# A change to a kernel

A Trainium2 kernel in raw Bass. Each change is traced through the code before it is run; then its result is given, and at the end why.

## The inputs

From the reference program:

~~~python
kernel_name = 'mk_adaln_d2_jaxref_r8_7bc368'
~~~

The reference program's inputs, by name, type and shape:

~~~text
L0_attn_hidden_states: float32 [1, 2048, 128]
L0_attn_q_w: float32 [1024, 128]
L0_attn_k_w: float32 [256, 128]
L0_attn_v_w: float32 [256, 128]
L0_attn_o_w: float32 [128, 1024]
L0_attn_dw_r: float32 [128, 1, 7]
L0_attn_pw_r: float32 [128, 128]
L0_attn_dw_i: float32 [128, 1, 7]
L0_attn_pw_i: float32 [128, 128]
L0_attn_gate_w: float32 [128, 128]
L0_attn_alpha_raw: float32 [1]
L0_ffn_w1_w: float32 [512, 128]
L0_ffn_w1_s: float32 [512]
L0_ffn_w2_w: float32 [512, 128]
L0_ffn_w2_s: float32 [512]
L0_ffn_h1_w: float32 [512, 512]
L0_ffn_h1_s: float32 [512]
L0_ffn_h2_w: float32 [512, 512]
L0_ffn_h2_s: float32 [512]
L0_ffn_w3_w: float32 [128, 512]
L0_ffn_w3_s: float32 [128]
L0_c: float32 [1, 128]
L0_wmod: float32 [128, 768]
L1_attn_qkv_w: float32 [384, 128]
L1_attn_qkv_b: float32 [384]
L1_attn_fc_w: float32 [128, 128]
L1_attn_fc_b: float32 [128]
L1_ffn_rw1: float32 [128, 512]
L1_ffn_rb1: float32 [512]
L1_ffn_rw2: float32 [512, 8]
L1_ffn_rb2: float32 [8]
L1_ffn_W1: float32 [8, 128, 512]
L1_ffn_b1: float32 [8, 512]
L1_ffn_W2: float32 [8, 512, 128]
L1_ffn_b2: float32 [8, 128]
L1_c: float32 [1, 128]
L1_wmod: float32 [128, 768]
~~~

## The kernel

This version passes the check below. Parts that the changes do not touch are left out, as marked.

~~~python
from collections import namedtuple
from contextlib import ExitStack
import numpy as np
import concourse.bass as bass
from concourse import mybir
F32 = mybir.dt.float32
F32R = mybir.dt.float32r
BF16 = mybir.dt.bfloat16
I32 = mybir.dt.int32
ALU = mybir.AluOpType
ACT = mybir.ActivationFunctionType
AX = mybir.AxisListType.X
P = 128
TOK = 2048
NT = TOK // P
TB = TOK // 512
# ... lines 17 to 23 left out
FF = 512
FB = FF // P
# ... lines 26 to 32 left out
CONSTS = [("ident", 128), ("before", 64), ("ones", 128), ("lo_q", 1), ("lo_k", 1), ("one_rows", 1)]
MODS = [("c", 2), ("wmod0", 768), ("wmod1", 768), ("dft", 4 * M), ("idft", 128), ("mask_row", 128),
        ("mask_col", 512)]
SPECTRAL = [("qw", 1024), ("kw", 256), ("vw", 256), ("ow", 1024), ("dw_r", KS), ("dw_i", KS), ("pw_r", 128),
            ("pw_i", 128), ("gate_w", 128), ("alpha", 1)]
FFN = [("w1", 512), ("w2", 512), ("h1", 2048), ("h2", 2048), ("w3", 512), ("s1", 4), ("s2", 4), ("hs1", 4),
# ... lines 39 to 41 left out
MOE = [("rw1", 512), ("rb1", 4), ("rw2", 32), ("rb2", 8), ("ew1", EXP * FF), ("eb1", EXP * FB),
       ("ew2", EXP * FF), ("eb2", 128)]
ROUTER = [("rw1", 512), ("rb1", 4), ("rw2", 32), ("rb2", 8), ("eb2", 128), ("eb1", EXP * FB)]
# ... lines 45 to 49 left out
SEMS = """x_in consts_in mods_in spectral_in ffn_in attn_in moe_in sigmoids silu_ready mod_ready vec stats ln_var ln_std
ln_z zT_ready hT_ready hT_first hT_second w_first w_second weight_split af_ready ah_ready bh_ready hb_free diag_ready tables bcast_ready bcast_copied dft_ready spec_copied dc_ready qkv_ready q_copied
kv_copied g_ready conv_step gelu_ready pw_ready pw_step y_ready
mask_ready s_ready s_max s_neg s_exp s_rcp p_ready pT_ready pT_copied o_ready o_copied aT_ready low_step
yT_ready yT_copied idft_ready x1_ready u_ready t_ready ug_ready a_ready h_ready b_ready w3_ready w3_scaled
# ... lines 55 to 61 left out
def adaln_pair(nc, x_in, consts_in, mods_in, spectral_in, ffn_in, attn_in, moe_in, out):
    with ExitStack() as ctx:
        def sb(name, shape, dt=F32, where=ctx, side=None):
            return where.enter_context(nc.sbuf_tensor(name, shape, dt, side=side))
        sem = namedtuple("Semaphores", SEMS)(*[ctx.enter_context(nc.semaphore(n)) for n in SEMS])
        ps = ctx.enter_context(nc.psum_tensor("ps", [P, 8, 512], F32))
# ... lines 68 to 71 left out
        CW = sb("CW", [P, width(CONSTS)])
# ... lines 73 to 92 left out
        gb = sb("gb", [P, 5, P])
        hcol = sb("hcol", [P, 2])
        fcg = sb("fcg", [P, P])
        hs = sb("hs", [P, FB])
        ss = sb("ss", [P, FB])
# ... lines 98 to 111 left out
        with l0:
            FW = sb("FW", [P, width(FFN)], where=l0)
            spectral = ExitStack()
            with spectral:
                DW = sb("DW", [P, width(MODS)], where=spectral)
                SW = sb("SW", [P, width(SPECTRAL)], where=spectral)
# ... lines 118 to 137 left out
            w1_ = [sb(f"w1_{i}", [P, 2, FF], F32R, where=l0, side="right") for i in range(2)]
            h1_ = [sb(f"h1_{i}", [P, FB * FF], F32R, where=l0, side="right") for i in range(2)]
            h2_ = [sb(f"h2_{i}", [P, FB * FF], F32R, where=l0) for i in range(2)]
            tanh_t = sb("tanh_t", [P, 2, 512], where=l0)
            ug = sb("ug", [P, 2, 512], where=l0)
            af = sb("af", [P, 2, 512], where=l0)
            bf = sb("bf", [P, 2, 512], where=l0)
            act_a = [sb(f"act_a{i}", [P, FB, 512], F32R, where=l0) for i in range(2)]
            act_b = [sb(f"act_b{i}", [P, FB, 512], F32R, where=l0) for i in range(2)]
            act_c = sb("act_c", [P, FB, 512], where=l0)
# ... lines 148 to 151 left out
        rw1_ = [sb(f"rw1_{i}", [P, FF], F32R, side="right") for i in range(2)]
        OnT = sb("OnT", [P, 2, 512], side="right")
        zx = sb("zx", [P, NT, 2, ROW], side="right")
        rh = sb("rh", [P, 2, FB, 512], side="right")
# ... lines 156 to 179 left out
        with l2:
# ... lines 181 to 199 left out
            w = sb("w", [P, 5, 2, FF], where=l2)
            own_expert = sb("own_expert", [P, TILES, EXP], where=l2)
            b1_parts = sb("b1_parts", [P, TILES, FB, EXP], where=l2)
            b1 = sb("b1", [P, TILES, FB], where=l2)
            w1h = sb("w1h", [P, 2, FF], F32R, where=l2)
            w1l = sb("w1l", [P, 2, FF], F32R, where=l2)
# ... lines 206 to 210 left out
            eh = sb("eh", [P, 2, FB, SLOTS], where=l2)
# ... lines 212 to 220 left out
        cw, dw_, sw, fw, aw, mw = (columns(t, p) for t, p in ((CW, CONSTS), (DW, MODS), (SW, SPECTRAL), (FW, FFN),
# ... lines 222 to 229 left out
        def cols(i, size):
            return slice(i * size, (i + 1) * size) if isinstance(i, int) else bass.ts(i, size)
        def due(count):
            return not isinstance(count, int) or count > 0
# ... lines 234 to 237 left out
        turns = [("nat", k, pair) for k in range(19) for pair in range(2)] + [("rows", 0)] \
            + [("nat", k, pair) for k in range(19, LEAD) for pair in range(2)]
        for s in range(256):
# ... lines 241 to 246 left out
            if s % 16 == rows_kt and s < 240:
                turns.append(("rows", s // 16 + 1))
        turns.append(("turn", 16))
        turn_at = {t: i for i, t in enumerate(turns)}
# ... lines 251 to 253 left out
        w_in = (sem.w_in0, sem.w_in1, sem.w_in2, sem.w_in3, sem.w_in4)
        read_in = (sem.read_in0, sem.read_in1, sem.read_in2, sem.read_in3, sem.read_in4)
        added = (sem.added0, sem.added1)
        tiles_read = [(TILES + 4 - n) // 5 for n in range(5)]
        row_at, choice_at, tile_at, limit_at, base_at, lower_at = 0, 32, 34, 57, 65, 73
        w1_at = width(MOE[:4])
# ... lines 260 to 266 stand in the diff
            at = turn_at[what]
            return 2 * (at % 2) if at <= last_nat else at % 2
        first_turn, last_turn = turn_bank("turn", 15), turn_bank("turn", 16)
        z_bank, rh_bank = (2, 3, 2, 3), (4, 5, 7, 6)
        reads = [sum(t[0] != "rows" for t in turns[:i + 1]) for i in range(len(turns))]
        def turn_read(*what):
            return reads[turn_at[what]]
        def wait_turn(engine, *what):
            at = turn_at[what]
            behind = at - 2 if at <= last_nat else at - 1
            if behind >= 0:
# ... lines 278 to 284 stand in the diff
        items = [("stack", n) for n in range(20)] + [("value", u) for u in range(NT // 2)] \
            + [("stack", n) for n in range(20, len(stacks))]
        item_at = {item: i for i, item in enumerate(items)}
        def between(part_):
            total = len(items) - early
            return items[early + total * part_ // (2 * LEAD):early + total * (part_ + 1) // (2 * LEAD)]
        def item_bank(*what):
            return 4 + item_at[what] % 4
        def wait_item_bank(engine, *what):
            if item_at[what] >= 4:
                kind, n = items[item_at[what] - 4]
                if kind == "value":
                    engine.wait_ge(sem.v_copied, n + 1)
                elif n < early:
# ... lines 299 to 305 stand in the diff
            at = norm_no(k, t) - 1
            return sum(b - a + 1 for _, a, b in norms[:at]) + 2 + t - norms[at][1]
        groups = [(ri, j) for ri in range(2) for j in range(KV)]
        low_bank = (0, 1, 4, 5)
        mod_cols = modv[:, :].rearrange("p (k three) -> p k three", three=3)
        shift, gate_raw = mod_cols[:, :, 0], mod_cols[:, :, 2]
        block_ = ctx.enter_context(nc.Block())
        @block_.sync
        def _(sp):
# ... lines 315 to 318 left out
            sp.dma_start(FW[:, :], ffn_in).then_inc(sem.ffn_in, 16)
# ... lines 320 to 322 left out
            sp.dma_start(MW[:, w1_at + P:w1_at + P + EXP * FB], moe_in[:, b1_at:b1_at + EXP * FB]).then_inc(sem.moe_in, 16)
# ... lines 324 to 335 left out
            def expert_weights(i):
# ... lines 337 to 339 left out
                sp.dma_start(w[:, i % 5, :, :], experts[:, :, bass.ds(e * FF, FF)]).then_inc(w_in[i % 5], 16)
# ... lines 341 to 365 left out
        def _(pool):
# ... lines 367 to 381 left out
            pool.wait_ge(sem.vec, 19)
            pool.tensor_scalar(diag[:, 2, :], ident, gv[:, 2:3], None, ALU.mult).then_inc(sem.diag_ready, 1)
            pool.tensor_tensor(hcol[:, 0:1], gv[:, 2:3], cv[:, 2:3], ALU.mult).then_inc(sem.vec, 1)
            pool.tensor_tensor(hcol[:, 1:2], gv[:, 2:3], modv[:, 6:7], ALU.mult).then_inc(sem.vec, 1)
            pool.wait_ge(sem.vec, 21)
            pool.tensor_scalar(diag[:, 3, :], ident, hcol[:, 0:1], None, ALU.mult).then_inc(sem.diag_ready, 1)
# ... lines 388 to 399 stand in the diff
                pool.tensor_copy(Qb[:, hg, :], Qs[:, hg, cols(qb, 512)]).then_inc(sem.q_filled, 1)
            def split_max(grp):
                at = 3 * grp
                pool.wait_ge(sem.m_top, grp + 1)
                if grp:
                    pool.wait_ge(sem.bank_ready, turn_at["rows", grp - 1] + 1)
# ... lines 406 to 409 left out
                pool.tensor_tensor(m2[:, :, 4:8], m2[:, :, 0:4], mhi[:, :].bitcast(F32).rearrange("p (q g) -> p q g", g=G4),
                                   ALU.subtract).then_inc(sem.m_step, 1)
            def stack(n):
                kq, hg, tb = stacks[n]
                pool.wait_ge(sem.kq_hi, n + 1)
                pool.wait_ge(sem.kq_full, n + 1 - early)
                pool.tensor_tensor((Ks, Qs)[kq][:, hg, tb * 512:tb * 512 + 512], full[:, n % 4, :], hi[:, n % 4, :].bitcast(F32),
                                   ALU.subtract).then_inc(sem.kq_done, 1)
# ... lines 418 to 424 left out
            pool.wait_ge(sem.kq_done, early)
# ... lines 426 to 431 left out
            pool.wait_ge(sem.kq_done, len(stacks))
            pool.wait_ge(sem.bcast_copied, 2)
            pool.tensor_tensor(fcg[:, :], aw["fc"], gb[:, 2, :], ALU.mult).then_inc(sem.gains_made, 1)
            pool.wait_ge(sem.ln_z, rows_made(2, 15))
            pool.wait_ge(sem.zT_ready, TB * 2)
            for b in range(TB):
                part_z, xt = z[:, 4 * b:4 * b + 4, :], x[:, 4 * b:4 * b + 4, :]
                pool.tensor_tensor(part_z, part_z, wide(gb[:, 3, :], [P, 4, P], 1), ALU.mult).then_inc(sem.z_scaled, 1)
                pool.tensor_tensor(xt, xt, wide(gb[:, 4, :], [P, 4, P], 1), ALU.add).then_inc(sem.z_scaled, 1)
# ... lines 441 to 443 left out
                split_max(grp)
                if grp <= 12:
                    fill((grp - 1) // 4 + 1, (grp - 1) % 4)
            pool.wait_ge(sem.index_real, 1)
            for c in range(2):
                pool.tensor_copy(zx[:, :, c, P], index_f[:, row_at + NT * c:row_at + NT * c + NT]).then_inc(sem.row_made, 1)
# ... lines 450 to 456 stand in the diff
                pool.wait_ge(sem.hT_first, TB + b + 1)
                block = slice(512 * b, 512 * b + 512)
                pool.tensor_tensor(hT1[1][:, block], hT[:, block], hT1[0][:, block].bitcast(F32), ALU.subtract) \
                    .then_inc(sem.hT_second, 1)
            pool.wait_ge(sem.row_made, 4)
            pool.wait_ge(sem.buf_zero, 16 * 11)
# ... lines 463 to 476 left out
        def _(act):
# ... lines 478 to 483 left out
            def ln_std(k, t=0):
                no = norm_no(k, t)
                mine = slice(*norms[no - 1][1:])
                act.wait_ge(sem.ln_var, no)
                act.activation(sd[:, mine], ve[:, mine], ACT.Sqrt).then_inc(sem.ln_std, 1)
            def ln_out(k, b):
                act.wait_ge(sem.zT_ready, TB * (k - 1) + b + 1)
                at = turned_bank(k, b)
                act.activation(hT[:, 512 * b:512 * b + 512], bank(at), ACT.Identity,
                               bias=modv[:, 3 * k:3 * k + 1], scale=cv[:, k:k + 1]).then_inc(sem.hT_ready, 1)
                if k != 2:
                    first = (hT0 if k == 1 else hT1)[0]
                    act.activation(first[:, 512 * b:512 * b + 512], bank(at), ACT.Identity,
                                   bias=modv[:, 3 * k:3 * k + 1], scale=cv[:, k:k + 1]) \
                       .then_inc(sem.hT_first, 1)
            ln_std(0)
# ... lines 500 to 508 left out
            for n in range(4):
                act.wait_ge(sem.qkv_ready, n + 1)
                act.activation(QT[:, 2 * n:2 * n + 2, :], bank(4 + n).rearrange("p (b n) -> p b n", b=2),
                               ACT.Copy).then_inc(sem.q_copied, 1)
            act.wait_ge(sem.qkv_ready, 5)
            act.wait_ge(sem.zero_set, 2)
            for half in range(2):
                rows = slice(64 * half, 64 * half + 64)
                act.activation(Kp[rows, :, half::2, :],
                               ps[rows, 0, :].rearrange("p (j r n) -> p r j n", j=2, r=2), ACT.Copy) \
                   .then_inc(sem.kv_copied, 1)
            act.wait_ge(sem.qkv_ready, 6)
            act.activation(Vl[:, :, :], bank(1).rearrange("p (r n) -> p r n", r=2), ACT.Copy) \
# ... lines 522 to 534 left out
            for i, (ri, j) in enumerate(groups):
                act.wait_ge(sem.pT_ready, i + 1)
                act.activation(PT[:, i % 2, :], bank(2 + i % 2), ACT.Copy).then_inc(sem.pT_copied, 1)
# ... lines 538 to 540 left out
                rows = slice(64 * (j % 2), 64 * (j % 2) + 64)
                act.activation(OT[rows, 4 * (j // 2):4 * (j // 2) + 4, ri, :],
                               ps[rows, 2 + i % 2, :].rearrange("p (b n) -> p b n", b=4), ACT.Copy) \
                   .then_inc(sem.o_copied, 1)
            for ri in range(2):
                act.wait_ge(sem.conv_step, 2 * KS - 1 + ri)
                act.activation(cacc[:, ri, :, :], cacc[:, ri, :, :], ACT.Gelu).then_inc(sem.gelu_ready, 1)
            for b in range(4):
                act.wait_ge(sem.yT_ready, b + 1)
# ... lines 550 to 561 stand in the diff
                for fb in range(FB):
                    act.wait_ge(sem.u_ready, 4 * tb + fb + 1)
                    act.activation(tanh_t[:, fb % 2, :], bank(fb % 2), ACT.Tanh, scale=hs[:, fb:fb + 1]) \
# ... lines 565 to 573 stand in the diff
                    if due(4 * tb + ob - 1):
                        act.wait_ge(sem.b_ready, 4 * tb + ob - 1)
                    act.activation(bf[:, ob % 2, :], bank(4 + ob % 2), ACT.Gelu, scale=fw["hs1"][:, ob:ob + 1]) \
                       .then_inc(sem.hb_free, 1)
            def ffn_c(tb, then=None):
                for ob in range(FB):
                    if ob == 2 and then:
                        then()
                    act.wait_ge(sem.h_ready, 8 * tb + 4 + ob + 1)
# ... lines 583 to 598 stand in the diff
                ffn_c(tb)
            ffn_b(TB - 1)
            ffn_c(TB - 1, lambda: ln_std(2))
            act.activation(idle_s[:, 2:3], cw["ones"][:, 0:1], ACT.Sqrt).then_inc(sem.tables, 1)
            for b in range(3):
                ln_out(2, b)
            ln_std(2, 12)
            act.wait_ge(sem.attn_in, 16)
            def stack(n):
                kq, hg, tb = stacks[n]
# ... lines 609 to 613 left out
                if n >= early:
                    act.activation(full[:, n % 4, :], bank(item_bank("stack", n)), ACT.Identity,
                                   bias=(kb_one, aw["qb1"])[kq][:, hg:hg + 1]).then_inc(sem.kq_full, 1)
            def value_tiles(u):
# ... lines 618 to 620 left out
                act.activation(V[:, 2 * u:2 * u + 2, :].rearrange("p t (h w) -> p t h w", w=VW)[:, :, :, 0:D1],
                               bank(item_bank("value", u)).rearrange("p (t h w) -> p t h w", t=2, w=VW)[:, :, :, 0:D1],
                               ACT.Copy).then_inc(sem.v_copied, 1)
            def copy_max_rows(grp):
                act.wait_ge(sem.bank_ready, turn_at["rows", grp] + 1)
                if due(grp):
                    act.wait_ge(sem.mrow_in, 32 * grp)
                act.activation(mT[:, :], ps[0:8, turn_bank("rows", grp), :], ACT.Copy).then_inc(sem.rows_read, 1)
            def exps(s):
                if s % 16 == (rows_kt + 1) % 16 and 0 < s < 240:
                    copy_max_rows(s // 16 + 1)
                for g in range(G4):
                    if s % 16 == 2 and g == 0 and s > 16:
                        act.wait_ge(sem.pv_ready, 16 * (s // 16))
                        act.activation(U[:, :], bank(6), ACT.Copy).then_inc(sem.u_copied, 1)
                    n = 4 * s + g
                    if g == 0:
                        if due(s - 3):
                            act.wait_ge(sem.pv_ready, s - 3)
# ... lines 640 to 649 stand in the diff
                for kind, n in between(part_):
                    (stack if kind == "stack" else value_tiles)(n)
                if part_ == 37:
                    copy_max_rows(0)
            for s in range(256):
                if s == 2:
                    act.wait_ge(sem.kq_done, len(stacks))
                exps(s)
            act.wait_ge(sem.pv_ready, 256)
            act.activation(U[:, :], bank(6), ACT.Copy).then_inc(sem.u_copied, 1)
            def modulated(b):
                act.wait_ge(sem.zT_ready, TB * 2 + b + 1)
                block = slice(512 * b, 512 * b + 512)
                act.activation(hT1[0][:, block], bank(z_bank[b]), ACT.Identity, bias=modv[:, 9:10], scale=cv[:, 3:4]) \
                   .then_inc(sem.hT_first, 1)
                act.activation(hT[:, block], bank(z_bank[b]), ACT.Identity, bias=modv[:, 9:10], scale=cv[:, 3:4]) \
                   .then_inc(sem.hT_ready, 1)
# ... lines 667 to 672 left out
            ln_std(3)
# ... lines 674 to 677 left out
            ln_std(3, 12)
# ... lines 679 to 682 left out
            for tb in range(1, TB):
                for fb in range(FB):
# ... lines 685 to 695 left out
            def hidden(i):
# ... lines 697 to 700 left out
                for fb in range(FB):
# ... lines 702 to 715 left out
            for tb in range(TB):
# ... lines 717 to 719 left out
                act.activation(gtT[:, tb % 2, :], ps[0:8, 6 + tb % 2, :], ACT.Copy).then_inc(sem.gtT_copied, 1)
# ... lines 721 to 726 left out
        def _(pe):
# ... lines 728 to 781 left out
            for i, (ri, j) in enumerate(groups):
# ... lines 783 to 801 left out
            for ri in range(2):
                pe.wait_ge(sem.gelu_ready, ri + 1)
                for half in range(2):
                    n = 2 * ri + half
                    pe.matmul(ps[:, 4 + n, 0:16 * NH_], sw[("pw_r", "pw_i")[ri]],
                              cacc[:, ri, 16 * half:16 * half + 16, :].rearrange("p c f -> p (c f)"),
# ... lines 808 to 820 left out
            def unread(to, count):
                for _ in range(count):
                    pe.matmul(bank(to), ident, aw["kw1"], start=True, stop=True)
            unread(1, 4)
            def z_transposes(k, b):
                pe.wait_ge(sem.ln_z, rows_made(k, 4 * b + 3))
# ... lines 827 to 834 stand in the diff
            def three(to, w, v, start, stop):
                pe.matmul(to, w[0], v[0], start=start, stop=False)
                pe.matmul(to, w[0], v[1], start=False, stop=False)
                return pe.matmul(to, w[1], v[0], start=False, stop=stop)
            def both(parts, *where):
                return [p[where] for p in parts]
            every = slice(None)
            def ffn_up(tb):
                v = both(hT0, every, cols(tb, 512))
                for fb in range(FB):
                    if due(4 * tb + fb - 1):
                        pe.wait_ge(sem.af_ready, 4 * tb + fb - 1)
# ... lines 847 to 855 stand in the diff
                        if ob == 0:
                            pe.wait_ge(ready, 4 * tb + fb + 1)
                        col = fb * FF + ob * P
                        last = three(bank(4 + ob % 2), both(w, every, slice(col, col + P)),
                                     both(src, every, fb), fb == 0, fb == FB - 1)
                    last.then_inc(sem.h_ready, 1)
            def ffn_down(tb):
# ... lines 863 to 865 left out
                for qt in range(4):
                    for fb in range(FB):
                        last = pe.matmul(ps[:, 6, qt * P:qt * P + P], act_c[:, fb, qt * P:qt * P + P],
                                         fw["w3"][:, fb * P:fb * P + P], start=(fb == 0), stop=(fb == FB - 1))
                last.then_inc(sem.w3_ready, 1)
            pe.wait_ge(sem.hT_second, 1)
            pe.wait_ge(sem.w_second, 3)
            ffn_up(0)
            pe.wait_ge(sem.diag_ready, 4)
# ... lines 875 to 889 stand in the diff
                ffn_down(tb - 1)
                ffn_up(tb + 1)
                ffn_hidden(tb, 1)
            ffn_hidden(TB - 1, 0)
            ffn_down(TB - 2)
            ffn_hidden(TB - 1, 1)
            ffn_down(TB - 1)
            for b in range(3):
                z_transposes(2, b)
            def stack(n):
                kq, hg, tb = stacks[n]
# ... lines 901 to 910 left out
            def nat(k, pair):
# ... lines 912 to 918 left out
                for g in (2 * pair, 2 * pair + 1):
                    rows = slice(32 * g, 32 * g + 32)
                    last = pe.matmul(bank(turn_bank("nat", k, pair) + g % 2), Qb[rows, hg, qt * P:qt * P + P],
                                     Ks[rows, hg, c * 512:c * 512 + 512], start=True, stop=True)
                last.then_inc(sem.bank_ready, 1)
            def max_rows(grp):
                pe.wait_ge(sem.m_step, 3 * (grp + 1))
                wait_turn(pe, "rows", grp)
                for qt in range(4):
                    last = pe.transpose(ps[0:8, turn_bank("rows", grp), qt * P:qt * P + P], m2[:, qt, :], ident)
# ... lines 929 to 935 left out
            def values(s, half):
                hg, kt = s // 16 % 4, s % 16
                if kt == 0 and half == 0:
                    if due(s // 16):
                        pe.wait_ge(sem.u_copied, s // 16)
                queries = slice(256 * half, 256 * half + 256)
                for g in range(G4):
                    if half == 0:
                        pe.wait_ge(sem.exp_done, 4 * s + g + 1)
                    col = (4 * hg + g) * VW
                    last = pe.matmul(ps[32 * g:32 * g + VW, 6, queries], V[:, kt, col:col + VW],
                                     probs[:, 4 * ((s + 2) % 4) + g, queries], start=(kt == 0 and half == 0),
                                     stop=(kt == 15 and half == 1), skip_group_check=True)
                if half:
# ... lines 950 to 954 left out
            def keep_warm():
                for g in (2, 3):
                    rows = slice(32 * g, 32 * g + 32)
                    pe.matmul(bank(g), Ks[rows, 0, 0:P], Ks[rows, 0, 0:512], start=True, stop=True)
# ... lines 959 to 986 left out
            def step(s):
# ... lines 988 to 990 left out
                def scores(g):
# ... lines 992 to 994 left out
                    rows = slice(32 * g, 32 * g + 32)
                    pe.matmul(score(n), Ks[rows, hg, kt * P:kt * P + P], Qb[rows, hg, :],
# ... lines 997 to 1014 left out
                    values(s - 2, 1)
                if kt == turn_kt and s > 16:
                    turn_outputs(s // 16)
                if kt == rows_kt and s < 240:
                    max_rows(s // 16 + 1)
# ... lines 1020 to 1028 stand in the diff
            pe.wait_ge(sem.kq_done, early)
            for k in range(LEAD):
                for half in range(2):
                    nat(k, half)
                    for kind, n in between(2 * k + half):
                        (stack if kind == "stack" else value_tiles)(n)
                if k == 18:
                    max_rows(0)
            pe.wait_ge(sem.kq_full, len(stacks) - 3 - early)
            unread(item_bank("stack", len(stacks) - 4), 3)
            pe.wait_ge(sem.kq_full, len(stacks) - early)
# ... lines 1040 to 1045 left out
            for s in (254, 255):
                for half in range(2):
                    values(s, half)
            pe.wait_ge(sem.aux_ready, 3)
            turn_outputs(16)
            def turn_z(b):
                pe.wait_ge(sem.ln_z, rows_made(3, 4 * b + 3))
                if b > 1:
                    pe.wait_ge(sem.hT_ready, TB * 2 + b - 1)
                for i in range(4):
# ... lines 1056 to 1062 stand in the diff
                        pe.wait_ge(sem.rh_copied, 4 * tb + fb - 3)
                    three(bank(rh_bank[fb]), both(rw1_, every, slice(fb * P, fb * P + P)), both(hT1, every, cols(tb, 512)),
                          True, True).then_inc(sem.rh_ready, 1)
            def router_scores(tb):
                pe.wait_ge(sem.rh_copied, 4 * tb + 4)
                pe.wait_ge(sem.aux_ready, 4)
                if tb > 1:
                    pe.wait_ge(sem.sc_read, tb - 1)
                for qt in range(4):
                    for fb in range(FB):
                        last = pe.matmul(ps[:, tb % 2, qt * EXP:qt * EXP + EXP], rh[:, tb % 2, fb, qt * P:qt * P + P],
                                         mw["rw2"][:, fb * EXP:fb * EXP + EXP], start=(fb == 0), stop=(fb == FB - 1))
                last.then_inc(sem.sc_ready, 1)
            def places(tb):
                pe.wait_ge(sem.moe_consts, 1)
                pe.wait_ge(sem.index_real, 1)
                if tb < 2:
# ... lines 1080 to 1086 stand in the diff
                          start=True, stop=False, skip_group_check=True)
                for q in range(3):
                    pe.matmul(to[:, q + 1:4, :], cw["ones"], wide(picks[:, 4 * tb + q, :], [P, 3 - q, EXP], 1),
                              start=False, stop=False, skip_group_check=True)
                for b in range(tb):
                    pe.matmul(to, cw["ones"], wide(part[:, b, :], [P, 4, EXP], 1), start=False, stop=False, skip_group_check=True)
# ... lines 1093 to 1137 left out
            unread(1, 8)
# ... lines 1139 to 1145 left out
            def up(i):
                pe.wait_ge(sem.w1_lo, i + 1)
                pe.wait_ge(sem.gl_ready, i + 1)
                for fb in range(FB):
                    if i:
                        pe.wait_ge(sem.eh_copied, 4 * (i - 1) + fb + 1)
                    at = slice(fb * P, fb * P + P)
                    three(up_bank(fb)[:, 0:SLOTS], (w1h[:, i % 2, at], w1l[:, i % 2, at]), (ghh[:, i % 2, :], ghl[:, i % 2, :]), True, True) \
                        .then_inc(sem.eh_ready, 1)
            def down(i):
# ... lines 1156 to 1159 left out
                for q in range(2):
                    for fb in range(FB):
                        last = pe.matmul(ps[:, 2 + i % 2, q * P:q * P + P], eh[:, i % 2, fb, q * P:q * P + P],
                                         w[:, i % 5, 1, fb * P:fb * P + P], start=(fb == 0), stop=(fb == FB - 1))
# ... lines 1164 to 1183 left out
        def _(dve):
# ... lines 1185 to 1190 left out
            def variance(k, t=0):
                no = norm_no(k, t)
                first, last = norms[no - 1][1:]
                dve.wait_ge(sem.stats, 32 * k + 2 * last)
                dve.tensor_scalar(ve[:, first:last], mv[:, first:last, 1], 1e-5, None, ALU.add).then_inc(sem.ln_var, 1)
            def inverse(k, t=0):
                no = norm_no(k, t)
                mine = slice(*norms[no - 1][1:])
                dve.wait_ge(sem.ln_std, no)
                dve.reciprocal(rstd[:, mine], sd[:, mine]).then_inc(sem.ln_z, 1)
                dve.wait_ge(sem.ln_z, rows_made(k, norms[no - 1][1]) - 1)
            def normal(k, first, last):
                for t in range(first, last):
                    to = z[:, t, :] if k < 3 else zx[:, t, 0, 0:P]
                    dve.tensor_scalar(to, x[:, t, :], mv[:, t, 0:1], rstd[:, t:t + 1],
                                      ALU.subtract, ALU.mult).then_inc(sem.ln_z, 1)
            def ln(k):
                variance(k)
                inverse(k)
                normal(k, 0, NT)
# ... lines 1211 to 1239 left out
            dve.tensor_tensor(alx[:, :], gv[:, 0:1], alg[:, :], ALU.subtract).then_inc(sem.vec, 1)
# ... lines 1241 to 1289 left out
            dve.wait_ge(sem.ffn_in, 16)
            for i in range(2):
                dve.tensor_copy(w1_[0][:, i, :], fw[("w1", "w2")[i]]).then_inc(sem.w_first, 1)
                dve.wait_ge(sem.w_first, i + 1)
                dve.tensor_tensor(w1_[1][:, i, :], fw[("w1", "w2")[i]], w1_[0][:, i, :].bitcast(F32),
                                  ALU.subtract).then_inc(sem.w_second, 1)
            dve.tensor_copy(h1_[0][:, :], fw["h1"]).then_inc(sem.w_first, 1)
            dve.wait_ge(sem.w_first, 3)
            dve.tensor_tensor(h1_[1][:, :], fw["h1"], h1_[0][:, :].bitcast(F32), ALU.subtract) \
# ... lines 1299 to 1309 left out
            for n in range(4):
                ri, c = n // 2, slice(16 * (n % 2), 16 * (n % 2) + 16)
# ... lines 1312 to 1322 left out
            dve.wait_ge(sem.ffn_in, 16)
            dve.wait_ge(sem.attn_in, 16)
            dve.wait_ge(sem.consts_in, 16)
            dve.tensor_tensor(w3g[:, :], fw["s3"], gv[:, 1:2], ALU.mult).then_inc(sem.vec, 1)
# ... lines 1327 to 1331 left out
            dve.tensor_scalar(hs[:, :], fw["s1"], 0.5, None, ALU.mult).then_inc(sem.vec, 1)
            dve.wait_ge(sem.vec, 14)
            dve.tensor_tensor(ss[:, :], hs[:, :], fw["s2"], ALU.mult).then_inc(sem.vec, 1)
# ... lines 1335 to 1341 left out
            dve.tensor_tensor(fcbg[:, :], fcb_all[:, :], gv[:, 2:3], ALU.mult).then_inc(sem.vec, 1)
            dve.wait_ge(sem.vec, 19)
            def add_spectral(b):
                dve.wait_ge(sem.idft_ready, b + 1)
                xt = x[:, 4 * b:4 * b + 4, :]
                dve.tensor_tensor(xt, tiles4(bank((5 + b) % 8)), xt, ALU.add).then_inc(sem.x1_ready, 1)
# ... lines 1348 to 1357 stand in the diff
                dve.tensor_tensor(hT0[1][:, block], hT[:, block], hT0[0][:, block].bitcast(F32),
# ... lines 1359 to 1373 stand in the diff
                    dve.tensor_tensor(act_a[1][:, fb, :], af[:, fb % 2, :], act_a[0][:, fb, :].bitcast(F32),
                                      ALU.subtract).then_inc(sem.a_ready, 1)
                for fb in range(FB):
                    n = 4 * tb + fb + 1
                    dve.wait_ge(sem.t_ready, n)
                    dve.scalar_tensor_tensor(out=ug[:, fb % 2, :], in0=tanh_t[:, fb % 2, :], scalar=1.0,
                                             in1=bank(fb % 2), op0=ALU.add, op1=ALU.mult).then_inc(sem.ug_ready, 1)
                    dve.wait_ge(sem.ug_ready, n)
                    if due(n - 2):
                        dve.wait_ge(sem.a_ready, n - 2)
# ... lines 1384 to 1394 stand in the diff
            def ffn_out(tb):
                dve.wait_ge(sem.w3_ready, tb + 1)
                if due(tb):
                    dve.wait_ge(sem.x2_ready, tb)
                dve.tensor_tensor(w3t[:, :, :], tiles4(bank(6)), wide(gb[:, 0, :], [P, 4, P], 1),
                                  ALU.mult).then_inc(sem.w3_scaled, 1)
                dve.wait_ge(sem.w3_scaled, tb + 1)
# ... lines 1402 to 1412 stand in the diff
            with dve.Fori(1, TB - 1) as tb:
                ffn_b(tb)
                ffn_out(tb - 1)
                ffn_gates(tb + 1)
            ffn_b(TB - 1)
            ffn_out(TB - 2)
# ... lines 1419 to 1421 left out
            variance(2)
            inverse(2)
            normal(2, 0, 12)
# ... lines 1425 to 1427 left out
            variance(2, 12)
            inverse(2, 12)
            normal(2, 12, NT)
# ... lines 1431 to 1462 left out
            for n in range(early):
                kq, hg, tb = stacks[n]
                dve.wait_ge(sem.kq_ready, n + 1)
                dve.wait_ge(sem.kq_hi, n + 1)
                if kq:
                    dve.scalar_tensor_tensor(out=Qb[:, hg, :], in0=bank(item_bank("stack", n)), scalar=aw["qb1"][:, hg:hg + 1],
                                             in1=hi[:, n % 4, :].bitcast(F32), op0=ALU.add, op1=ALU.subtract).then_inc(sem.first_filled, 1)
                dve.scalar_tensor_tensor(out=(Ks, Qs)[kq][:, hg, tb * 512:tb * 512 + 512], in0=bank(item_bank("stack", n)),
                                         scalar=(kb_one, aw["qb1"])[kq][:, hg:hg + 1], in1=hi[:, n % 4, :].bitcast(F32),
                                         op0=ALU.add, op1=ALU.subtract).then_inc(sem.kq_done, 1)
# ... lines 1473 to 1477 left out
            dve.wait_ge(sem.kq_full, len(stacks) - early)
# ... lines 1479 to 1484 left out
            dve.tensor_tensor(eb2g[:, :], mw["eb2"][0:EXP, :], gb[0:EXP, 1, :], ALU.mult).then_inc(sem.moe_consts, 1)
# ... lines 1486 to 1540 left out
            variance(3)
            normalise(16)
            inverse(3)
            normal(3, 0, 4)
            turned(3)
            normal(3, 4, 8)
            residual(3)
            variance(3, 12)
            normal(3, 8, 12)
            inverse(3, 12)
            normal(3, 12, 16)
# ... lines 1552 to 1563 left out
                              cw["before"].rearrange("p (e j) -> p e j", e=EXP), ALU.mult).then_inc(sem.tab_step, 1)
# ... lines 1565 to 1579 left out
            dve.tensor_tensor(first_f[:, :], numbers, first_f[:, :], ALU.subtract).then_inc(sem.tab_step, 1)
# ... lines 1581 to 1586 left out
            def weights(i):
# ... lines 1588 to 1592 left out
                dve.tensor_tensor(w1l[:, i % 2, :], w[:, i % 5, 0, :], w1h[:, i % 2, :].bitcast(F32), ALU.subtract) \
                   .then_inc(sem.w1_lo, 1)
            def second_rows(i):
# ... lines 1596 to 1599 left out
                dve.tensor_tensor(ghl[:, i % 2, :], gh[:, i % 2, :], ghh[:, i % 2, :].bitcast(F32), ALU.subtract) \
                   .then_inc(sem.gl_ready, 1)
            def b1_table():
# ... lines 1603 to 1606 left out
                dve.tensor_tensor(b1_parts[:, :, :, :], wide(own_expert[:, :, :], [P, TILES, FB, EXP], 2),
                                  wide(mw["eb1"].rearrange("p (e f) -> p f e", f=FB), [P, TILES, FB, EXP], 1), ALU.mult).then_inc(sem.b1_step, 1)
                dve.wait_ge(sem.b1_step, 2)
                dve.tensor_reduce(b1[:, :, :], b1_parts[:, :, :, :], AX, ALU.add).then_inc(sem.b1_step, 1)
            def gates(part_):
                if part_ == 0:
                    dve.tensor_reduce(top[:, :], sc[:, :, :], AX, ALU.max).then_inc(sem.gate_step, 1)
                    dve.wait_ge(sem.gate_step, 1)
                    dve.tensor_tensor(sc[:, :, :], sc[:, :, :], wide(top[:, :], [P, NT, EXP], 2), ALU.subtract).then_inc(sem.gate_step, 1)
# ... lines 1616 to 1637 left out
            for i in range(TILES):
# ... lines 1639 to 1645 left out
                dve.tensor_tensor(ye[:, i % 2, :, :], ps[:, 2 + i % 2, 0:SLOTS].rearrange("p (q d) -> p q d", q=2),
                                  wide(gb[:, 1, :], [P, 2, P], 1), ALU.mult).then_inc(sem.scaled, 1)
# ... lines 1648 to 1663 left out
def _pack(pack, parts):
    cols = []
    for name, n in pack:
        a = np.asarray(parts[name], np.float32)
# ... lines 1668 to 1686 left out
        "before": np.tile(np.tril(np.ones((EXP, EXP)), -1).reshape(1, -1), (P, 1)),
# ... lines 1688 to 1699 left out
def kernel(**inputs):
# ... lines 1701 to 1714 left out
    ffn = {
        "w1": i["L0_ffn_w1_w"].T, "w2": i["L0_ffn_w2_w"].T, "h1": _blocks(i["L0_ffn_h1_w"].T),
        "h2": _blocks(i["L0_ffn_h2_w"].T), "w3": _blocks(i["L0_ffn_w3_w"].T), "s1": _columns(i["L0_ffn_w1_s"]),
# ... lines 1718 to 1733 left out
    moe = {
# ... lines 1735 to 1737 left out
        "ew2": _blocks(i["L1_ffn_W2"].reshape(EXP * FF, P)), "eb2": i["L1_ffn_b2"],
    }
    arrays = {
        "x_in": np.ascontiguousarray(i["L0_attn_hidden_states"].reshape(TOK, P)),
        "consts_in": _pack(CONSTS, consts), "mods_in": _pack(MODS, mods), "spectral_in": _pack(SPECTRAL, spectral),
        "ffn_in": _pack(FFN, ffn), "attn_in": _pack(ATTN, attn), "moe_in": _pack(MOE, moe),
# ... lines 1744 to 1751 left out
~~~

## The check

Each version is built for the chip and then run in the instruction-level simulator with its race detector on. The run must end, and the outputs must be finite and agree with the reference within bounds. A version can fail by a data race, a semaphore race, a deadlock, NaN or inf, wrong values, a read of memory that it has not written, or a refusal by the build. The simulator fills memory that was never written with NaN and refuses most reads of bytes that still belong to an earlier tile.

## Change 1, to the kernel above

~~~diff
--- before.py
+++ after.py
@@ -260,7 +260,7 @@
         b1_at, w2_at, b2_at = width(MOE[:5]), width(MOE[:6]), width(MOE[:7])
         experts = moe_in[:, w1_at:w1_at + 2 * (w2_at - w1_at)].rearrange("p (k c) -> p k c", k=2)
         def turned_bank(k, b):
-            return ((1, 4, 7, 6), (1, 2, 3, 0))[k - 1][b]
+            return ((1, 2, 6, 7), (1, 2, 3, 0))[k - 1][b]
         def up_bank(fb):
             return bank((0, 1, 4, 5)[fb])
         def turn_bank(*what):
@@ -278,7 +278,7 @@
                 engine.wait_ge(sem.bank_read, reads[behind])
                 if turns[behind][0] == "rows":
                     engine.wait_ge(sem.rows_read, turns[behind][1] + 1)
-        stacks = [(0, 0, tb) for tb in range(TB)] + [(1, 0, 0)] + [(0, 1, tb) for tb in range(TB)] \
+        stacks = [(0, 0, tb) for tb in range(TB - 1)] + [(1, 0, 0), (0, 0, TB - 1)] + [(0, 1, tb) for tb in range(TB)] \
             + [(1, hg, 0) for hg in range(1, HG)] + [(0, hg, tb) for hg in range(2, HG) for tb in range(TB)] \
             + [(1, hg, tb) for hg in range(HG) for tb in range(1, TB)]
         early = 5
@@ -299,7 +299,7 @@
                     engine.wait_ge(sem.kq_done, n + 1)
                 else:
                     engine.wait_ge(sem.kq_full, n + 1 - early)
-        norms = [(k, a, b) for k, parts in enumerate((((0, 16),), ((0, 4), (4, 8), (8, 12), (12, 16)), ((0, 12), (12, 16)), ((0, 12), (12, 16)))) for a, b in parts]
+        norms = [(k, a, b) for k, parts in enumerate((((0, 16),), ((0, 4), (4, 16)), ((0, 12), (12, 16)), ((0, 12), (12, 16)))) for a, b in parts]
         def norm_no(k, t):
             return 1 + [m == k and a <= t < b for m, a, b in norms].index(True)
         def rows_made(k, t):
@@ -388,12 +388,20 @@
             pool.tensor_tensor(hcol[:, 1:2], hcol[:, 1:2], fcbg[:, 0:1], ALU.add).then_inc(sem.vec, 1)
             pool.wait_ge(sem.vec, 22)
             pool.tensor_scalar(diag[:, 4, :], ident, hcol[:, 1:2], None, ALU.mult).then_inc(sem.diag_ready, 1)
-            pool.wait_ge(sem.hT_second, 2)
-            pool.wait_ge(sem.ffn_in, 16)
-            pool.tensor_copy(h2_[0][:, :], fw["h2"]).then_inc(sem.weight_split, 1)
+            def second_part(n):
+                pool.wait_ge(sem.ah_ready, n + 1)
+                fb = n % FB
+                pool.tensor_tensor(act_a[1][:, fb, :], af[:, fb % 2, :], act_a[0][:, fb, :].bitcast(F32),
+                                   ALU.subtract).then_inc(sem.a_ready, 1)
+            for n in range(FB):
+                second_part(n)
             pool.wait_ge(sem.weight_split, 1)
-            pool.tensor_tensor(h2_[1][:, :], fw["h2"], h2_[0][:, :].bitcast(F32), ALU.subtract) \
-                .then_inc(sem.weight_split, 1)
+            for fb in range(FB):
+                part_h = slice(fb * FF, fb * FF + FF)
+                pool.tensor_tensor(h2_[1][:, part_h], fw["h2"][:, part_h], h2_[0][:, part_h].bitcast(F32), ALU.subtract) \
+                    .then_inc(sem.weight_split, 1)
+            for n in range(FB, 2 * FB):
+                second_part(n)
             def fill(qb, hg):
                 if not (isinstance(qb, int) and qb == 0):
                     pool.wait_ge(sem.st_ready, 64 * (4 * (qb - 1) + hg + 1))
@@ -450,7 +458,7 @@
                 pool.memset(zx[:, :, c, P + 1:ROW], 0.0).then_inc(sem.row_made, 1)
             pool.wait_ge(sem.moe_in, 48)
             pool.tensor_copy(rw1_[0][:, :], mw["rw1"]).then_inc(sem.weight_split, 1)
-            pool.wait_ge(sem.weight_split, 3)
+            pool.wait_ge(sem.weight_split, 6)
             pool.tensor_tensor(rw1_[1][:, :], mw["rw1"], rw1_[0][:, :].bitcast(F32), ALU.subtract).then_inc(sem.weight_split, 1)
             for b in range(TB):
                 pool.wait_ge(sem.hT_ready, TB * 2 + b + 1)
@@ -550,12 +558,10 @@
                 act.activation(YT[:, 4 * b:4 * b + 4, :], tiles4(bank(1 + b)), ACT.Copy).then_inc(sem.yT_copied, 1)
             act.activation(idle_s[:, 0:1], cw["ones"][:, 0:1], ACT.Sqrt).then_inc(sem.tables, 1)
             ln_std(1)
-            ln_std(1, 4)
             ln_out(1, 0)
-            ln_out(1, 1)
             act.activation(idle_s[:, 1:2], cw["ones"][:, 0:1], ACT.Tanh).then_inc(sem.tables, 1)
             act.wait_ge(sem.vec, 19)
-            def ffn_gates(tb):
+            def ffn_gates(tb, then=None):
                 def first_part(fb):
                     act.wait_ge(sem.af_ready, 4 * tb + fb + 1)
                     act.activation(act_a[0][:, fb, :], af[:, fb % 2, :], ACT.Copy).then_inc(sem.ah_ready, 1)
@@ -565,9 +571,19 @@
                        .then_inc(sem.t_ready, 1)
                     if fb:
                         first_part(fb - 1)
+                if then:
+                    then()
                 first_part(FB - 1)
-            def ffn_b(tb):
+            def gains():
+                act.wait_ge(sem.bcast_ready, 5)
+                act.activation(gb[:, 0:4, :], ps[:, 7, :].rearrange("p (n d) -> p n d", n=4), ACT.Copy).then_inc(sem.bcast_copied, 1)
+                act.activation(gb[:, 4, :], ps[:, 6, 0:P], ACT.Copy).then_inc(sem.bcast_copied, 1)
+            def split_h2():
+                act.activation(h2_[0][:, :], fw["h2"], ACT.Copy).then_inc(sem.weight_split, 1)
+            def ffn_b(tb, then=None):
                 for ob in range(FB):
+                    if ob and then:
+                        then[ob - 1]()
                     act.wait_ge(sem.h_ready, 8 * tb + ob + 1)
                     act.activation(act_b[0][:, ob, :], bank(4 + ob % 2), ACT.Gelu, scale=fw["hs1"][:, ob:ob + 1]) \
                        .then_inc(sem.bh_ready, 1)
@@ -583,16 +599,10 @@
                     act.activation(act_c[:, ob, :], bank(4 + ob % 2), ACT.Gelu, scale=fw["hs2"][:, ob:ob + 1]) \
                        .then_inc(sem.hb_free, 1)
             ffn_gates(0)
-            act.wait_ge(sem.bcast_ready, 5)
-            act.activation(gb[:, 0:4, :], ps[:, 7, :].rearrange("p (n d) -> p n d", n=4), ACT.Copy).then_inc(sem.bcast_copied, 1)
-            act.activation(gb[:, 4, :], ps[:, 6, 0:P], ACT.Copy).then_inc(sem.bcast_copied, 1)
-            ffn_b(0)
-            ln_std(1, 8)
-            ln_std(1, 12)
-            ffn_gates(1)
-            ffn_c(0)
-            ln_out(1, 2)
-            ln_out(1, 3)
+            ln_std(1, 4)
+            ffn_b(0, (gains, lambda: ln_out(1, 1), split_h2))
+            ffn_gates(1, lambda: ln_out(1, 2))
+            ffn_c(0, lambda: ln_out(1, 3))
             with act.Fori(1, TB - 1) as tb:
                 ffn_b(tb)
                 ffn_gates(tb + 1)
@@ -640,10 +650,10 @@
                     act.wait_ge(sem.st_ready, n + 1)
                     act.activation(probs[:, 4 * ((s + 2) % 4) + g, :], score(n), ACT.Exp, scale=SCALE1) \
                        .then_inc(sem.exp_done, 1)
-            for n in range(3):
+            for n in range(4):
                 stack(n)
             ln_out(2, 3)
-            for n in range(3, early):
+            for n in range(4, early):
                 stack(n)
             act.activation(idle_s[:, 3:4], cw["ones"][:, 0:1], ACT.Exp).then_inc(sem.tables, 1)
             for part_ in range(2 * LEAD):
@@ -827,8 +837,7 @@
                 for i in range(4):
                     last = pe.transpose(ps[:, turned_bank(k, b), i * P:i * P + P], z[:, 4 * b + i, :], ident)
                 last.then_inc(sem.zT_ready, 1)
-            for b in range(2):
-                z_transposes(1, b)
+            z_transposes(1, 0)
             pe.wait_ge(sem.x1_ready, TB)
             unread(5, 2)
             pe.wait_ge(sem.ffn_in, 16)
@@ -847,9 +856,11 @@
                     three(bank(fb % 2), both(w1_, every, 0, slice(fb * P, fb * P + P)), v, True, True)
                     three(bank(2 + fb % 2), both(w1_, every, 1, slice(fb * P, fb * P + P)), v, True, True) \
                         .then_inc(sem.u_ready, 1)
-            def ffn_hidden(tb, half):
+            def ffn_hidden(tb, half, then=None):
                 src, w, ready = ((act_a, h1_, sem.a_ready), (act_b, h2_, sem.b_ready))[half]
                 for ob in range(FB):
+                    if ob == 2 and then:
+                        then()
                     if due(8 * tb + 4 * half + ob - 1):
                         pe.wait_ge(sem.hb_free, 8 * tb + 4 * half + ob - 1)
                     for fb in range(FB):
@@ -875,15 +886,14 @@
             for n in range(5):
                 pe.matmul(ps[:, 7 - n // 4, n % 4 * P:n % 4 * P + P], cw["ones"], diag[:, n, :], start=True, stop=True) \
                   .then_inc(sem.bcast_ready, 1)
-            pe.wait_ge(sem.hT_ready, 2)
-            ffn_hidden(0, 0)
-            pe.wait_ge(sem.hT_second, 2)
-            ffn_up(1)
-            pe.wait_ge(sem.weight_split, 2)
-            ffn_hidden(0, 1)
+            ffn_hidden(0, 0, lambda: z_transposes(1, 1))
             pe.wait_ge(sem.bcast_copied, 2)
             z_transposes(1, 2)
             z_transposes(1, 3)
+            pe.wait_ge(sem.hT_second, 2)
+            ffn_up(1)
+            pe.wait_ge(sem.weight_split, 5)
+            ffn_hidden(0, 1)
             pe.wait_ge(sem.hT_second, TB)
             with pe.Fori(1, TB - 1) as tb:
                 ffn_hidden(tb, 0)
@@ -1020,9 +1030,10 @@
             for n in range(early):
                 if n == 2:
                     pe.wait_ge(sem.w3_scaled, TB)
-                if n == 3:
+                if n == 4:
+                    unread(7, 1)
                     z_transposes(2, 3)
-                pe.wait_ge(sem.hT_ready, TB + 1 + (n if n < TB else 0))
+                pe.wait_ge(sem.hT_ready, TB + 1 + stacks[n][2])
                 stack(n)
             pe.wait_ge(sem.hT_ready, TB * 2)
             unread(0, 3)
@@ -1056,7 +1067,7 @@
                     last = pe.transpose(ps[:, z_bank[b], i * P:i * P + P], zx[:, 4 * b + i, 0, 0:P], ident)
                 last.then_inc(sem.zT_ready, 1)
             def router(tb):
-                pe.wait_ge(sem.weight_split, 4)
+                pe.wait_ge(sem.weight_split, 7)
                 pe.wait_ge(sem.hT_second, TB + tb + 1)
                 for fb in range(FB):
                     if tb:
@@ -1080,7 +1091,6 @@
                     pe.wait_ge(sem.hT_ready, TB * 2 + tb + 3)
                 else:
                     pe.wait_ge(sem.placed, tb - 1)
-                    unread(2 + tb % 2, 2)
                 pe.wait_ge(sem.picked, tb + 1)
                 to = ps[:, 2 + tb % 2, 0:4 * EXP].rearrange("p (q e) -> p q e", e=EXP)
                 pe.matmul(to, cw["ones"][0:1, :], wide(index_f[0:1, base_at:base_at + EXP], [1, 4, EXP], 1),
@@ -1348,10 +1358,6 @@
             def statistics(b):
                 dve.wait_ge(sem.x1_ready, b + 1)
                 ln_stats(1, b)
-                variance(1, 4 * b)
-            def rows(b):
-                inverse(1, 4 * b)
-                normal(1, 4 * b, 4 * b + 4)
             def second_parts(b):
                 block = slice(512 * b, 512 * b + 512)
                 dve.wait_ge(sem.hT_first, b + 1)
@@ -1359,15 +1365,17 @@
                                   ALU.subtract).then_inc(sem.hT_second, 1)
             add_spectral(0)
             statistics(0)
+            variance(1)
             add_spectral(1)
-            statistics(1)
-            rows(0)
+            inverse(1)
+            normal(1, 0, 4)
             add_spectral(2)
             add_spectral(3)
-            rows(1)
+            statistics(1)
             second_parts(0)
-            second_parts(1)
             statistics(2)
+            statistics(3)
+            variance(1, 4)
             def ffn_gates(tb):
                 def second_part(fb):
                     dve.wait_ge(sem.ah_ready, 4 * tb + fb + 1)
@@ -1384,11 +1392,14 @@
                     dve.scalar_tensor_tensor(out=af[:, fb % 2, :], in0=ug[:, fb % 2, :], scalar=ss[:, fb:fb + 1],
                                              in1=bank(2 + fb % 2), op0=ALU.mult, op1=ALU.mult) \
                        .then_inc(sem.af_ready, 1)
-                    if fb:
+                    if fb and not (isinstance(tb, int) and tb < 2):
                         second_part(fb - 1)
-                second_part(FB - 1)
-            def ffn_b(tb):
+                if not (isinstance(tb, int) and tb < 2):
+                    second_part(FB - 1)
+            def ffn_b(tb, then=None):
                 for ob in range(FB):
+                    if ob and then:
+                        then[ob - 1]()
                     dve.wait_ge(sem.hb_free, 8 * tb + ob + 1)
                     dve.tensor_tensor(act_b[1][:, ob, :], bf[:, ob % 2, :], act_b[0][:, ob, :].bitcast(F32),
                                       ALU.subtract).then_inc(sem.b_ready, 1)
@@ -1402,11 +1413,10 @@
                 xt = x[:, cols(tb, 4), :]
                 dve.tensor_tensor(xt, xt, w3t[:, :, :], ALU.add).then_inc(sem.x2_ready, 1)
             ffn_gates(0)
-            statistics(3)
-            ffn_b(0)
+            inverse(1, 4)
+            normal(1, 4, 8)
+            ffn_b(0, (lambda: normal(1, 8, 12), lambda: normal(1, 12, 16), lambda: second_parts(1)))
             ffn_gates(1)
-            rows(2)
-            rows(3)
             second_parts(2)
             second_parts(3)
             dve.wait_ge(sem.bcast_copied, 2)
~~~

### Trace

1. Hunks in order.
- `turned_bank`: for k=1 the banks go from (1,4,7,6) to (1,2,6,7).
- `stacks`: item 3 becomes (1,0,0) and item 4 becomes (0,0,3).
- `norms`: k=1 now has parts (0,4) and (4,16), which alters `ln_var`, `ln_std` and `ln_z` counts.
- Pool: `second_part` for n 0..7 (`ah_ready`, `a_ready`, `af`, `act_a`), and h2's second part in four pieces (`weight_split`).
- Pool: router wait 3→6.
- Act: `ln_std(1,4)`, `ln_out(1,1..3)`, `gains` and `split_h2` are moved.
- Act: early stacks are split 4+1 around `ln_out(2,3)`.
- PE: only `z_transposes(1,0)` stays early; `ffn_hidden` takes a `then`; the rest is reordered; `weight_split` 2→5.
- PE early loop: transposes at n==4, `unread(7,1)` added, `hT_ready` wait by `stacks[n][2]`.
- PE router: 4→7. `places`: `unread` dropped.
- DVE: `rows` dropped, statistics and normals moved, `second_part` skipped for int tb<2, `then` callbacks in `ffn_b`.

2. `norms` arithmetic. `rows_made(1,3)` = 17+2+3 = 22: 17 for k=0, one inverse, four rows. For (4,16), the base is 22, the inverse is number 23 and the wait is rows_made(1,4)-1 = 23. `rows_made(1,7)`=27, (1,11)=31, (1,15)=35. `normal(1,4,8)`, `(8,12)` and `(12,16)` make exactly these. `variance(1,4)` waits for stats 32+32=64, after `statistics(3)`. `ln_var` and `ln_std` number 3 match on both engines. Closed.

3. `weight_split`: Act adds 1 and Pool waits for 1 before its own first increment, so only Act's increment can meet it. Pool then adds 4, giving 5, which is PE's wait in `ffn_hidden(0,1)`. `rw1_[0]` gives 6 and `rw1_[1]` gives 7, as waited. Pool's lost `ffn_in` wait: Act reads `fw["h2"]` after `act.wait_ge(sem.vec, 19)`, and DVE made the last of these vec values, 19 among them, after `dve.wait_ge(sem.ffn_in, 16)`. Pool itself also waited for vec. Closed.

4. `a_ready` has two makers. Can DVE's increments mix with Pool's? DVE in tb=0,1 makes none. In the loop, `ffn_gates(tb + 1)` gets a non-int, so `second_part` is issued. For tb=2, fb=1, n=10 and DVE waits `a_ready` >= 8 before its first `second_part`. Pool's eight are therefore complete. `af[:, fb % 2]` is rewritten only after `a_ready` n-2, which follows Pool's read. `act_a[1]` for tb=1 is written after `ah_ready` 5, which Act gives after `h_ready` 4, so `ffn_hidden(0,0)` has finished reading. Closed.

5. Deadlock around tb=0.
- PE `ffn_hidden(0,0)` issues ob 0 and 1 on `a_ready` 4. At ob 2 it needs `ln_z` 27. DVE makes that after `ffn_gates(0)`, needing only `ln_std(1,4)`, which Act issues before `ffn_b(0)`.
- Act ob 0, `gains` (bcast_ready 5 already issued), ob 1, then `ln_out(1,1)` on zT_ready 2, which PE issues before its ob 2.
- Act ob 2 needs `b_ready` 1, then comes `split_h2`. DVE makes `b_ready` 1, rows 8..11, `b_ready` 2, rows 12..15, `b_ready` 3, then `second_parts(1)` on hT_first 2.
- PE transposes b=2,3, then waits hT_second 2 and runs `ffn_up(1)`.
- DVE n=7 waits `a_ready` 5; Pool reaches it after the h2 pieces, which need `weight_split` 1 from Act. Act `ln_out(1,2)` has its transposes already. `ln_out(1,3)` in `ffn_c(0)` at ob 2 comes before DVE `second_parts(3)`.

No cycle appears.

6. Banks for k=1. Bank 2 at `z_transposes(1,1)`: the last reader of `ffn_up(0)` in bank 2 is DVE af 3, and PE has waited `a_ready` 4, which implies `af_ready` 4. Then `ffn_up(1)` writes bank 2 after hT_second 2, which follows both Act reads. Banks 6 and 7: transposes come after `bcast_copied` 2, and `ffn_down(0)` after hT_second TB. Dropping `pe.wait_ge(sem.hT_ready, 2)` guarded the old bank 4, which k=1 no longer uses. Closed.

7. PE early loop. `item_bank` returns `4 + item_at[what] % 4` and `items` begins with stacks 0..19, so the stacks 0,1,2,3,4 take banks 4,5,6,7,4. By hand:
- n=0..2: (0,0,0), (0,0,1), (0,0,2) wait hT_ready 5, 6, 7.
- n=3: (1,0,0) waits hT_ready 5 and `stack(3)` fills bank 7.
- n=4: `unread(7,1)` runs first, then `z_transposes(2,3)`, then hT_ready 8 and `stack(4)`.

Act's `ln_out(2,3)` sits after its stack 3 and before stack 4, which matches; no deadlock there.

8. Is bank 7 free when `unread(7,1)` writes it? `unread` is `pe.matmul(bank(to), ident, aw["kw1"], start=True, stop=True)`, with no wait of its own. It overwrites the whole of bank 7 (`kw1` is used at the bank's width, as the pass's other fillers do). `stack(3)` has just put the query product there. Its readers are Act's high part (lines left out) and, in print, DVE: for n=3, `dve.wait_ge(sem.kq_ready, 4)`, `kq_hi` 4, then `scalar_tensor_tensor(out=Qb..., in0=bank(item_bank("stack", n)), ...)` and again into `Qs`. Both take `in0` from bank 7.

9. Could some wait of PE lie between? Between the last matmul of `stack(3)` and `unread(7,1)` the loop has only the tests of n. `w3_scaled` is waited at n==2, before. The left-out lines of `stack` can carry waits before its matmuls, but DVE waits for `kq_ready` 4, the signal that the product of stack 3 is ready, so no reader can be finished before that product. PE's waits that cover `kq_done` 4, `pe.wait_ge(sem.kq_done, early)` and the one in `wait_item_bank` for item 7, the next user of bank 7, come later. The other fillers keep the rule: `unread(0, 3)` follows hT_ready TB*2, and `unread(item_bank("stack", len(stacks) - 4), 3)` follows `kq_full`.

10. Consequence. The PSUM page of the Trainium skill says that TensorE writing a bank while VectorE or ScalarE reads the same bank and quadrant is a collision. It also says accesses should be guarded by semaphore per bank. Here PE's write and the DVE reads of bank 7 have no order at all. If the filler finishes before them, Q's first block would hold ident.T @ kw1 instead of the query product.

11. Remaining places. `places` loses a filler only; `placed` is still waited. Early stacks with `hT_ready` TB+1+tb cover their tb blocks.

12. Weighing: counts, shared semaphores and the reordering hold. The one fault is `unread(7, 1)` against the bank of `stack(3)`, unordered on every schedule. It is met as a race between PE's write and the reads of bank 7, ahead of any wrong value reaching the output.

Verdict before the run: it fails with a data race (chance of passing: 6 in 100).

### Result

The version failed with a data race.

~~~text
PsumBankConflict: PSUM bank conflict (core 0): Activation READ(ps) and the earlier PE WRITE(ps) both use PSUM bank 7, partitions 0-31, and nothing orders them: the earlier instruction is PE instruction #742 and engine Activation is only synchronized with PE instructions through #741.
Prior Instruction I-5563 :  PE Matmult out=[dt.float32@ps_set+3584:[[4096, 128], [1, 512]]] in=[dt.float32@AW_set:[[1673, 128], [1, 512]], dt.float32@CW_set:[[323, 128], [1, 128]]] start_tensor_calc=True stop_tensor_calc=True tile_size=(128, 128) tile_position=(0, 0) 
Current Instruction I-1845 : ACT Activation wait:S[kq_ready]>=4 out=[dt.float32r@probs_set+3584:[[8192, 128], [1, 512]]] in=[dt.float32@ps_set+3584:[[4096, 128], [1, 512]], dt.float32@qb_lo_set:[[4, 128], [1, 1]], dt.float32@CW_set+320:[[323, 128], [1, 1]], 0] func=ActivationFunctionType.Identity  update:S[kq_hi]++1
~~~

## Trying a fix

Steps 8 to 10 found it. PE #742 is `unread(7, 1)` (byte 3584 of `AW_set`/`CW_set` operands aside, output `ps_set+3584` is bank 7); ACT I-1845 reads stack 3's product after `kq_ready` 4, covering PE only through #741. The filler needs a bank whose readers PE has already waited out.

~~~diff
--- before.py
+++ after.py
@@ -1032,5 +1032,5 @@
                     pe.wait_ge(sem.w3_scaled, TB)
                 if n == 4:
-                    unread(7, 1)
+                    unread(0, 1)
                     z_transposes(2, 3)
                 pe.wait_ge(sem.hT_ready, TB + 1 + stacks[n][2])
~~~

Bank 0 is written next by `z_transposes(2, 3)` anyway. Its last readers, `tanh_t` and `ug` of `ffn_up(3)`, precede `a_ready` 16, which PE waited for in `ffn_hidden(TB - 1, 0)`; the k=2 transposes before this point use banks 1, 2 and 3. The filler stays before the transposes and no count moves. The remaining risk is a second fault elsewhere in the large reordering, hidden until now. Chance of passing: 90 in 100.

The patched version passed the check.

The pass confirms that bank 7 was the fault and shows none behind it in the simulator; the patched version was not run on a chip. The patch cures the fault: the filler stays before the transposes, adds no wait and gives up nothing of the change. The cause's "byte 3584 of `AW_set`/`CW_set` operands" is false: 3584 is `ps_set`'s offset in float32 elements, 7 × 512, and those operands carry no offset.

## Why change 1 failed

The deciding rule, that two engines' accesses to one PSUM bank and quadrant need an order, comes from the PSUM page of the Trainium skill. Before the change PE's early loop had no filler, and `z_transposes(2, 3)` wrote bank 0, which holds no stack product. By that page a chip would be harmed too: TensorE writing a bank while ScalarE reads it raises `PSUM_COLLISION` and gives wrong data.

The trace in hindsight. The forecast before the run was right. Steps 8 and 9 decided it and hold: the filler's bank is the one `stack(3)` had just filled, and no PE wait lies between. The reported reader is the one step 8 listed as "Act's high part (lines left out)". The DVE reads put beside it are not the reported pair, though the printed DVE loop reads bank 7 too and has no order against the filler either. Steps 8 and 9 rested partly on the left-out body of `stack`; the message confirms the missing order for Act. The pass of the patched version supports steps 2 to 7, the counts and the absence of a deadlock, in the simulator.

To carry over. When a filler matmul is added or PE work is reordered between two products, work out the filler's bank and find the PE wait that covers every reader of the last product in that bank and the quadrants the filler writes; the product's own ready signal does not cover a write issued after it.
